# A change to a kernel

A Trainium2 kernel in raw Bass. Each change is traced through the code before it is run; then its result is given, and at the end why.

## The inputs

From the reference program:

~~~python
kernel_name = 'mk_gnn_ffn_d4_gnn_r32_be2b57'
~~~

The reference program's inputs, by name, type and shape:

~~~text
x: float32 [625, 768]
src: int32 [20000]
dst: int32 [20000]
L0_gnn_W1s: float32 [768, 768]
L0_gnn_b1s: float32 [768]
L0_gnn_W1d: float32 [768, 768]
L0_gnn_b1d: float32 [768]
L0_gnn_attn1: float32 [8, 96]
L0_gnn_ln1_w: float32 [768]
L0_gnn_ln1_b: float32 [768]
L0_gnn_Wos: float32 [768, 768]
L0_gnn_bos: float32 [768]
L0_gnn_Wod: float32 [768, 768]
L0_gnn_bod: float32 [768]
L0_gnn_attno: float32 [1, 768]
L0_gnn_lno_w: float32 [768]
L0_gnn_lno_b: float32 [768]
L0_ffn_router_w: float32 [768, 8]
L0_ffn_router_b: float32 [8]
L0_ffn_w1: float32 [8, 768, 3072]
L0_ffn_b1: float32 [8, 3072]
L0_ffn_w2: float32 [8, 3072, 768]
L0_ffn_b2: float32 [8, 768]
L1_gnn_W1: float32 [1024, 768]
L1_gnn_att_src1: float32 [8, 128]
L1_gnn_att_dst1: float32 [8, 128]
L1_gnn_b1: float32 [1024]
L1_gnn_W2: float32 [768, 1024]
L1_gnn_att_src2: float32 [1, 768]
L1_gnn_att_dst2: float32 [1, 768]
L1_gnn_b2: float32 [768]
L1_ffn_w_in: float32 [128, 768]
L1_ffn_g_in: float32 [768]
L1_ffn_w_out: float32 [768, 64]
L1_ffn_g_out: float32 [64]
L2_gnn_W: float32 [768, 768]
L2_gnn_b: float32 [768]
L2_ffn_gate_w: float32 [768, 6]
L2_ffn_gate_b: float32 [6]
L2_ffn_w1: float32 [6, 768, 96]
L2_ffn_b1: float32 [6, 96]
L2_ffn_w2: float32 [6, 96, 768]
L2_ffn_b2: float32 [6, 768]
L3_gnn_W1: float32 [768, 768]
L3_gnn_a_src1: float32 [4, 192]
L3_gnn_a_dst1: float32 [4, 192]
L3_gnn_b1: float32 [768]
L3_gnn_W2: float32 [768, 768]
L3_gnn_a_src2: float32 [4, 192]
L3_gnn_a_dst2: float32 [4, 192]
L3_gnn_b2: float32 [768]
L3_ffn_router_w: float32 [8, 768]
L3_ffn_router_b: float32 [8]
L3_ffn_expert_w: float32 [8, 768, 768]
L3_ffn_expert_b: float32 [8, 768]
~~~

## The kernel

This version passes the check below. Parts that the changes do not touch are left out, as marked.

~~~python
from contextlib import ExitStack
import numpy as np
import concourse.bass as bass
from concourse import mybir
F32 = mybir.dt.float32
BF16 = mybir.dt.bfloat16
F16 = mybir.dt.float16
F32R = mybir.dt.float32r
I32 = mybir.dt.int32
U32 = mybir.dt.uint32
ACT = mybir.ActivationFunctionType
ALU = mybir.AluOpType
AX_X = mybir.AxisListType.X
P = 128
SPLIT = 112
N = 625
R = 125
T = N // R
D = 768
KD = D // P
E = 20000
ET = -(-E // P)
EU = 8
CH = 16
HA = 392
ES = (E + T * (P - 1)) // P
NB = 16
GW = D + 8
FF = 3072
FC = 2
NG = FF // (P * FC)
G1 = KD * FC * P + FC
# ... lines 33 to 39 stand in the diff
G3 = KD // 2 * D
HALF = 313
HALVES = ((0, HALF), (HALF, N))
NEGBIG = -1.0e30
TINY = 1.0e-16
LN_EPS = 1.0e-5
ROUND = 12582912.0
def count_segments():
    out = []
    for c in range(T):
        a, end = c * N, (c + 1) * N
        while a < end:
            b = min(end, (a // 512 + 1) * 512)
            out.append((c, a, b, a % 512 == 0))
            a = b
    return out
HEADS = [
    dict(h=8, c=96, kind="table"),
    dict(h=1, c=768, kind="table"),
    dict(h=8, c=128, kind="gat"),
    dict(h=1, c=768, kind="gat"),
    dict(h=1, c=768, kind="average"),
    dict(h=4, c=192, kind="gat"),
    dict(h=4, c=192, kind="gat"),
# ... lines 64 to 69 left out
TR_CHUNKS = [6, 6, 6, 6, 8, 6, 6, 6, 6, 6, 6]
# ... lines 71 to 82 left out
    if n == 0:
        return lambda s: (s % 8, s // 8)
    return lambda s: (s // T, s % T)
def units_before(n, kinds):
    return sum(T * s["h"] for s in HEADS[:n] if s["kind"] in kinds)
def build(nc, ins, out):
    ctx = ExitStack()
    with ctx:
        def sb(name, shape, dt=F32):
            return ctx.enter_context(nc.sbuf_tensor(name, shape, dt))
        def sem(name):
            return ctx.enter_context(nc.semaphore(name))
        def wait(eng, s, value):
            if isinstance(value, int) and value <= 0:
# ... lines 97 to 106 stand in the diff
        with ExitStack() as early:
            w1s = early.enter_context(nc.sbuf_tensor("w1s", [P, 2, 2, G2], F32R))
            w2s = early.enter_context(nc.sbuf_tensor("w2s", [P, 2, 2, G2], F32R))
            hid2 = early.enter_context(nc.sbuf_tensor("hid2", [P, 2, 2, FC * TU], F32R))
            urowsT2 = early.enter_context(nc.sbuf_tensor("urowsT2", [P, 2, KD * TU], F32R))
        with ExitStack() as early:
            XT2 = early.enter_context(nc.sbuf_tensor("XT2", [P, 2, KD, NP], F32R))
            w3s = early.enter_context(nc.sbuf_tensor("w3s", [P, 4, 2, G3], F32R))
        WB = sb("WB", [P, 2 * 6144])
        O = sb("O", [P, T, 1024])
        F = sb("F", [P, T, 1024])
        PB = sb("PB", [P, 3840])
        X = sb("X", [R, T, D])
        XN = sb("XN", [P, T, D])
        XT = sb("XT", [P, 8, N])
        C = sb("C", [P, T, N])
        NEG = sb("NEG", [P, T, N])
        W = sb("W", [P, 4, N])
        PT = sb("PT", [P, 2, T, R])
        idx = sb("idx", [P, 2 * ES], I32)
# ... lines 127 to 132 stand in the diff
        AT = sb("AT", [8, T, R])
        iota8 = sb("iota8", [P, 8])
        stats = sb("stats", [R, T, 2, 6])
        mv = sb("mv", [R, T, 2])
        var = sb("var", [R, T])
        rstd = sb("rstd", [R, T])
        mhalf = sb("mhalf", [R, T])
        tile_at = sb("tile_at", [P, ES + 1], F16)
        a_s = sb("a_s", [R, T, 8])
        a_d = sb("a_d", [R, T, 8])
        mx = sb("mx", [R, 4])
        nmx = sb("nmx", [R, 4])
        den = sb("den", [R, 4])
        rden = sb("rden", [R, 8])
# ... lines 147 to 149 left out
        dots = sb("dots", [P, EU, 8])
        lgr = sb("lgr", [P, EU, 8])
# ... lines 152 to 165 left out
        before = sb("before", [R, R])
# ... lines 167 to 191 left out
                        for k in range(3)]
        spread = Wz[:, 1200:1200 + T * ET].rearrange("p (b t) -> p b t", b=T)
        tile_of, place_in, src1, dst1 = [F[:, k, GW:GW + ET] for k in range(4)]
        qgap = [F[:, k, GW + 160:GW + 224].bitcast(F16) for k in range(2)]
        ohq = [(O if b < 15 else F)[:, b % 15 // 3 if b < 15 else 4, GW + 64 * (b % 3):GW + 64 * (b % 3) + 64].bitcast(F16)
               for b in range(NB)]
        ohv = [(Wz[:, 1024 + ES * b:1024 + ES * (b + 1)] if b < 9 else PTz[:, ES * (b - 9):ES * (b - 8)]).bitcast(F16)
               for b in range(NB)]
        oht = [O[:, k, GW:GW + 63].bitcast(BF16) for k in range(4)]
        ohs = [Wz[:, 320 * k:320 * k + (N + 1) // 2].bitcast(BF16) for k in range(4)]
        tails = [F[:, k, GW + 232:GW + 240] for k in range(4)]
        gs = [WB[:, u * GW:(u + 1) * GW] for u in range(EU)]
        attx = WB[:, EU * GW:(EU + 1) * GW]
        ohT = [WB[0:R, (EU + 1) * GW + P * b:(EU + 1) * GW + P * (b + 1)] for b in range(2)]
# ... lines 206 to 213 stand in the diff
        uw3 = [C[:, :, :].rearrange("p t n -> p (t n)")[:, 0:G3], NEG[:, :, :].rearrange("p t n -> p (t n)")[:, 0:G3]]
        hidT = WB[0:64, 3072:3072 + N].rearrange("p (t n) -> p t n", t=T)
        uout = Fz[:, 0:SU * D].rearrange("p (s d) -> p s d", s=SU)
        urows = Fz[:, SU * D:2 * SU * D].rearrange("p (s d) -> p s d", s=SU)
        hid = Fz[:, 2 * SU * D:2 * SU * D + 2 * FC * TU].rearrange("p (u n) -> p u n", u=2)
        uw1 = [XN[:, :, :].rearrange("p t d -> p (t d)")[:, G1 * u:G1 * (u + 1)] for u in range(2)]
        uw2 = [PB[:, G2 * u:G2 * (u + 1)] for u in range(2)]
        yT = XTz[:, 0:KD * TU].rearrange("p (k n) -> p k n", k=KD)
        picked = [PB[:, 0:T * D].rearrange("p (t d) -> p t d", t=T), O[:, :, 0:D]]
        def mask(of=None):
            return (of or NEG)[0:R, :, :].rearrange("p t n -> p (t n)")
        def par(slot, width, w=None):
            return PB[0:R, slot * width:slot * width + (w or width)]
        PS = ctx.enter_context(nc.psum_tensor("PS", [P, 8, 512], F32))
# ... lines 228 to 241 left out
        s_pm = sem("edges_moved")
        s_sorted = sem("sorted_edges_ready")
        s_idt = sem("targets_turned")
        s_idc = sem("targets_copied")
        s_seed = sem("sum_banks_opened")
        s_idw = sem("turned_targets_stored")
        s_idb = [sem(f"target_spread{b}_loaded") for b in range(2)]
        s_rem = sem("rest_of_counts_added")
        s_ca = sem("first_columns_copied")
        s_za = sem("first_columns_added")
        s_wa = sem("first_columns_weighed")
        s_tt = sem("turned_onehots_ready")
        s_zp = sem("target_rows_added")
# ... lines 255 to 261 stand in the diff
        s_cnt = sem("counts_ready")
        s_link = sem("vector_link")
        s_mh = sem("minus_half_ready")
        s_var = sem("variances_ready")
        s_rstd = sem("rstds_ready")
        s_mom = sem("row_variances_ready")
        s_root = sem("row_rstds_ready")
        s_rows = sem("rows_ready")
        s_trp = sem("transposed_in_psum")
        s_trc = sem("transposed_copied")
        s_par = sem("params_loaded")
        s_pfree = sem("params_used")
        s_wl = [sem(f"linear_weights{u}") for u in range(2)]
        s_linp = sem("linear_in_psum")
        s_line = sem("linear_evacuated")
        s_frow = sem("table_rows_ready")
        s_tab = sem("tables_written")
        s_gat = [sem(f"rows_gathered{u}") for u in range(EU)]
        s_gc = sem("source_rows_copied")
        s_ng = sem("node_gaps_ready")
        s_ohs = sem("source_onehots_ready")
        s_mul = sem("edge_products_ready")
# ... lines 284 to 290 stand in the diff
        s_ast = sem("terms_copied")
        s_bc = sem("source_terms_broadcast")
        s_many = sem("counts_above_zero_ready")
        s_ln = sem("logarithms_ready")
        s_v = sem("edge_terms_ready")
        s_lm = sem("masked_logits_ready")
        s_e = sem("exps_ready")
        s_p = sem("weights_ready")
        s_tp = sem("weights_transposed")
        s_pt = sem("weights_copied")
        s_op = sem("sums_in_psum")
        s_out = sem("sums_evacuated")
        s_neg = sem("negative_parts_ready")
        s_elu = sem("elu_exps_ready")
# ... lines 305 to 386 left out
        def _(sp):
            def in_two(out, rows, sem):
                for a, b in ((0, SPLIT), (SPLIT, R)):
                    sp.dma_start(out(a, b), rows(a, b)).then_inc(sem, 16)
            def params(g):
                wait(sp, s_pfree, g)
                width, names = PARAMS[g]
                for k, name in enumerate(names):
                    n = ins[name].shape[1]
                    sp.dma_start(PB[:, k * width:k * width + n], ins[name].to_broadcast([P, n]))\
                      .then_inc(s_par, 16)
            def fill_tables():
                sp.wait_ge(s_zero, 1)
                zeros = NEG[:, :, :].rearrange("p t n -> p (t n)")
                flat8 = logits8[0:N * N].rearrange("n h -> (n h)").rearrange("(a p c) -> a p c", a=8, p=R)
                for a, b in ((0, SPLIT), (SPLIT, R)):
# ... lines 403 to 412 stand in the diff
                for c in range(chunks):
                    q = g * chunks + c
                    if c >= 2:
                        sp.wait_ge(s_tt, ES * g + CH * (c - 1))
                    a, b = CH * c, min(CH * (c + 1), ES)
                    sp.dma_start(spread_ids[q % 2][:, 0:(b - a) * P],
                                 targets[a:b].rearrange("(o t) p -> o (t p)", o=1).to_broadcast([P, (b - a) * P]))\
                      .then_inc(s_idb[q % 2], 16)
            def linear_weights(n):
                k, width, _ = LINEARS[n]
                sp.dma_start(wlin[n % 2][:, 0:k * width], ins[LIN_W[n]]).then_inc(s_wl[n % 2], 16)
            def router(n):
                if n:
                    sp.wait_ge(s_mixp, T * n)
# ... lines 427 to 430 left out
            sp.dma_start(idx[:, 0:2 * ET], ins["edges"].rearrange("p t k -> p (t k)")).then_inc(s_idx, 16)
            sp.dma_start(iota, ins["iota"]).then_inc(s_idx, 16)
            sp.dma_start(ident[:], ins["ident"]).then_inc(s_idx, 16)
            in_two(lambda a, b: X[a:b], lambda a, b: ins["x"].rearrange("(t p) d -> p t d", p=R)[a:b], s_x)
# ... lines 435 to 438 left out
            for g in range(2):
# ... lines 440 to 442 left out
                else:
                    sp.wait_ge(s_out, units_before(g, ("table",)))
                    linear_weights(2)
                    linear_weights(3)
                for t in range(T):
                    sp.wait_ge(s_frow, T * 2 * g + t + 1)
                    in_two(lambda a, b: src_rows[t * R + a:t * R + b, :], lambda a, b: F[a:b, t, 0:GW], s_tab)
                if g == 0:
                    sp.wait_ge(s_idc, 1)
                    sp.dma_start(targets[0:P], idT[:, 0, :]).then_inc(s_idw, 16)
                    sp.dma_start(targets[P:ES], idT[0:ES - P, 1, :]).then_inc(s_idw, 16)
                    sp.wait_ge(s_idw, 32)
                spread_targets(g)
                if g == 0:
                    for k in range(2):
                        sp.wait_ge(s_sc[k], 16 * ((ES + 1 - k) // 2))
                    for t in range(T):
                        if t >= 2:
                            sp.wait_ge(s_lm, 8 * (t - 1))
# ... lines 462 to 471 stand in the diff
                first_load(g, expert)
            def first_load(g, expert):
                sp.dma_start(uw1[g % 2], ins["L0_ffn_w1"][bass.ds(expert * NG + g, 1)]
                             .rearrange("o p n -> p (o n)")).then_inc(s_w1[g % 2], 16)
            def second_weights(u, g, expert):
                wait(sp, s_lo2, u * NG + g - 1)
                sp.dma_start(uw2[g % 2], ins["L0_ffn_w2"][bass.ds(expert * NG + g, 1)]
                             .rearrange("o p n -> p (o n)")).then_inc(s_w2[g % 2], 16)
            def unit_loads(u):
                sp.wait_ge(s_ut, u * (KD // 2) + KD // 2)
                sp.dma_start(urows, slot_rows.rearrange("(u s p) d -> u p s d", s=SU, p=P)[bass.ds(u + 1, 1)]
                             .rearrange("o p s d -> p (o s) d")).then_inc(s_ux, 16)
                this = sp.value_load(uexp[0:1, bass.ds(u, 1)], min_val=0, max_val=7)
                then = sp.value_load(uexp[0:1, bass.ds(u + 1, 1)], min_val=0, max_val=7)
# ... lines 486 to 494 left out
            sp.wait_ge(s_plan, 2)
            units = sp.value_load(nunits[0:1, 0:1], min_val=1, max_val=NU)
            expert = sp.value_load(uexp[0:1, 0:1], min_val=0, max_val=7)
            sp.wait_ge(s_scr, 16 * 2 * T)
            sp.dma_start(urows, slot_rows[0:TU].rearrange("(s p) d -> p s d", s=SU)).then_inc(s_ux, 16)
            first_load(0, expert)
            second_weights(0, 0, expert)
            first_load(1, expert)
            unit_loads(0)
            def units_from(u):
                with sp.If(units > u):
                    unit_loads(u)
                    if u + 1 < NU:
# ... lines 508 to 514 stand in the diff
            params(2)
            params(3)
            sp.wait_ge(s_sec, 3)
            params(4)
            sp.dma_start(WB[:, 0:768], ins["L1_ffn_w_in"]).then_inc(s_bw, 16)
            sp.dma_start(WB[0:64, 768:1536], ins["L1_ffn_w_out"]).then_inc(s_bw, 16)
            sp.wait_ge(s_sec, 4)
            params(5)
            linear_weights(6)
            sp.wait_ge(s_sec, 5)
            router(1)
            sp.dma_start(WB[:, 0:3456], ins["L2_ffn_w1"]).then_inc(s_m2w, 16)
            sp.dma_start(WB[0:96, 3456:3456 + 4608], ins["L2_ffn_w2"]).then_inc(s_m2w, 16)
            sp.dma_start(WB[0:96, 8064:8070], ins["L2_ffn_b1"]).then_inc(s_m2w, 16)
# ... lines 529 to 544 left out
            in_two(lambda a, b: rows[a:b], lambda a, b: X[a:b], s_store)
            sp.wait_ge(s_store, 32)
        @block.gpsimd
        def _(pool):
            norms = [n for n in range(ROOTS) if n not in NOT_NORMS]
            def root(n, t):
                pool.wait_ge(s_mom, root_count(n, t))
                pool.tensor_tensor(rstd[:, t:t + 1], var[:, t:t + 1], mhalf[:, t:t + 1], ALU.pow).then_inc(s_root, 1)
            def rsqrt(n):
                if n in norms:
                    for t in range(T):
                        root(n, t)
                else:
                    pool.wait_ge(s_var, NOT_NORMS.index(n) + 1)
                    pool.tensor_tensor(degr[:] if n == 9 else rstd[:], degv[:] if n == 9 else var[:], mhalf[:], ALU.pow)\
                        .then_inc(s_rstd, 1)
            LAG = 6
            def gathers(i):
                u = i % EU
                pool.indirect_dma_start(
                    out=gs[u], out_offset=None, in_=src_rows,
                    in_offset=bass.IndirectOffsetOnAxis(ap=source[:, i:i + 1], axis=0)).then_inc(s_gat[u], 16)
            def scatter(i, g):
                pool.wait_ge(s_lg, ES * g + i + 1)
                if g == 0:
                    wait(pool, s_sc[i % 2], 16 * (i // 2))
# ... lines 571 to 577 stand in the diff
            def edges(g):
                pool.wait_ge(s_tab, 32 * T * (g + 1))
                pool.wait_ge(s_line, 4 * T * (g + 1))
                if g == 0:
                    pool.wait_ge(s_sorted, 1)
                for i in range(ES + LAG):
                    if i < ES:
                        gathers(i)
                    if g == 0 and i == LAG:
                        pool.wait_ge(s_zeroed, LOGITS0)
                    if i >= LAG:
                        scatter(i - LAG, g)
            pool.memset(NEG[:], 0.0).then_inc(s_zero, 1)
# ... lines 591 to 605 stand in the diff
                root(3, t)
            pool.wait_ge(s_zslots, SLOTS0)
            pool.wait_ge(s_slots, 1)
            for k in range(2):
                for t in range(T):
                    pool.indirect_dma_start(
                        out=slot_rows, out_offset=bass.IndirectOffsetOnAxis(ap=slots[:, k, t:t + 1], axis=0),
                        in_=XN[0:R, t, :], in_offset=None).then_inc(s_scr, 16)
            pool.wait_ge(s_plan, 2)
            units = pool.value_load(nunits[0:1, 0:1], min_val=1, max_val=NU)
            def unit_store(u):
                pool.wait_ge(s_uy, u * SU + SU)
                pool.dma_start(slot_outs.rearrange("(u s p) d -> u p s d", s=SU, p=P)[bass.ds(u, 1)]
                               .rearrange("o p s d -> p (o s) d"), uout).then_inc(s_us, 16)
# ... lines 620 to 628 left out
            for t in range(T):
                for k in range(2):
                    pool.indirect_dma_start(
                        out=picked[k][0:R, t, :], out_offset=None, in_=slot_outs,
                        in_offset=bass.IndirectOffsetOnAxis(ap=slots[:, k, t:t + 1], axis=0)).then_inc(s_gat[t], 16)
            for n in range(4, ROOTS):
                rsqrt(n)
        @block.tensor
        def _(pe):
# ... lines 638 to 648 left out
            def turn_targets():
                pe.wait_ge(s_sorted, 1)
                pe.transpose(PS[:, 1, 0:P], idf[:, 1, 0:P], ident[:])
                pe.transpose(PS[0:ES - P, 1, P:2 * P], idf[:, 1, P:ES], ident[:]).then_inc(s_idt, 1)
            def block(i):
                return pe.value_load(chunk[0:1, i:i + 1], min_val=0, max_val=T - 1)
            def first_edges():
                pe.wait_ge(s_line, 2 * T * 2)
                pe.wait_ge(s_zero, 1)
                for bank in (2, 3, 4, 5, 6, 7, 0, 1):
                    if bank == 1:
                        pe.wait_ge(s_idc, 1)
                    mm = pe.matmul(PS[:, bank, :], NEG[:, 0, 0:P], iota[:, 0:512], start=True, stop=False,
# ... lines 662 to 702 left out
            def transpose_rows(n, src):
                per = TR_CHUNKS[n] // 2
                for t in range(T):
                    pe.wait_ge(s_rows, T * n + t + 1)
                    for half in range(2):
                        g = 2 * T * n + 2 * t + half
                        wait(pe, s_trc, g - 3)
                        for k in range(per):
                            kk = half * per + k
                            tr = pe.transpose(PS[:, g % 4, k * R:(k + 1) * R],
                                              src[0:R, t, kk * P:(kk + 1) * P], ident[0:R, 0:R])
                        tr.then_inc(s_trp, 1)
            def linear(n, between=None):
# ... lines 716 to 718 left out
                pe.wait_ge(s_wl[n % 2], 16 * (n // 2 + 1))
# ... lines 720 to 730 left out
            def attend(n):
                h, c, kind = HEADS[n]["h"], HEADS[n]["c"], HEADS[n]["kind"]
                soft = units_before(n, ("table", "gat"))
                gat = units_before(n, ("gat",))
                every = units_before(n, ("table", "gat", "average"))
                gats = sum(s["kind"] == "gat" for s in HEADS[:n])
                heads = sum(s["h"] for s in HEADS[:n] if s["kind"] == "gat")
# ... lines 738 to 745 left out
                def turn(s):
                    t = place(s)[1]
                    if kind == "average":
                        src = C[0:R, t, :]
                    else:
                        pe.wait_ge(s_e, soft + s + 1)
                        src = W[0:R, s % 4, :]
                    wait(pe, s_pt, every + s - 1)
                    for b in range(T):
                        tr = pe.transpose(PSz[0:R, 1024 * (1 + s % 2) + b * P:1024 * (1 + s % 2) + b * P + R],
                                          src[:, b * R:(b + 1) * R], ident[0:R, 0:R])
# ... lines 757 to 771 left out
                if kind == "gat":
# ... lines 773 to 778 left out
                for s in range(units):
                    if kind == "gat" and place(s)[1] == T - 1 and place(s)[0] + 1 < h:
# ... lines 781 to 808 left out
            def expert_out(done, t, u, lhs, rhs, last_u=None):
                wait(pe, s_md, done - 1)
# ... lines 811 to 912 left out
            def mixture1():
                w1 = WB[:, 0:3456].rearrange("p (e k f) -> p e k f", e=6, k=KD)
                w2 = WB[0:96, 3456:3456 + 4608].rearrange("p (e d) -> p e d", e=6)
                hT = Oz[0:96, 0:2 * N].rearrange("p (u n) -> p u n", u=2)
                pe.wait_ge(s_m2w, 48)
                for e in range(6):
                    for hf, (a, b) in enumerate(HALVES):
# ... lines 920 to 929 left out
            def mixture2():
                def two_experts(j):
                    for u in range(2):
                        pe.wait_ge(s_l3, j * 4 + 2 * u + 2)
                        for t in range(T):
                            d = u * T + t
                            wait(pe, s_md, MB3 + d + j * (2 * T) - 1)
                            for half in range(2):
                                for k in range(KD):
                                    for n, (a, b) in enumerate(((0, 0), (0, 1), (1, 0))):
# ... lines 940 to 949 left out
            def bit_layer():
                w1 = WB[:, 0:768].rearrange("p (k o) -> p k o", k=KD)
# ... lines 952 to 966 left out
                for t in range(T):
                    wait(pe, s_badd, t - 1)
                    for half in range(2):
                        mm = pe.matmul(PS[0:R, 4 * (t % 2) + 2 + half, 0:384], hidT[:, t, :],
                                       WB[0:64, 768 + half * 384:768 + (half + 1) * 384], start=True, stop=True)
# ... lines 972 to 1021 left out
        def _(act):
            def transpose_rows(n):
                per = TR_CHUNKS[n] // 2
                for t in range(T):
                    for half in range(2):
                        g = 2 * T * n + 2 * t + half
                        act.wait_ge(s_trp, g + 1)
                        act.copy(XT[:, half * per:(half + 1) * per, t * R:(t + 1) * R],
                                 PS[:, g % 4, 0:per * R].rearrange("p (k n) -> p k n", k=per)).then_inc(s_trc, 1)
# ... lines 1031 to 1048 left out
            def source_gap(i):
                act.activation(sgap, iota16, ACT.Abs, bias=idf[:, 0, i:i + 1], scale=-1.0).then_inc(s_ng, 1)
# ... lines 1051 to 1054 left out
            def first_edges():
# ... lines 1056 to 1061 left out
                for i in range(ES):
                    u = i % EU
                    act.wait_ge(s_gat[u], 16 * (i // EU + 1))
# ... lines 1065 to 1075 left out
            def second_edges():
                act.wait_ge(s_seed, 2)
                for i in range(ES):
                    u = i % EU
                    act.wait_ge(s_gat[u], 16 * ((ES - u + EU - 1) // EU + i // EU + 1))
# ... lines 1081 to 1085 left out
            def attend(n):
                h, kind = HEADS[n]["h"], HEADS[n]["kind"]
                soft = units_before(n, ("table", "gat"))
                every = units_before(n, ("table", "gat", "average"))
                gats = sum(s["kind"] == "gat" for s in HEADS[:n])
                heads = sum(s["h"] for s in HEADS[:n] if s["kind"] == "gat")
                units = T * h
                place = unit_place(n)
                if kind == "gat":
# ... lines 1095 to 1097 left out
                for s in range(units + 2):
                    if kind == "gat" and s < units:
# ... lines 1100 to 1104 left out
                    if kind != "average" and 1 <= s <= units:
# ... lines 1106 to 1195 left out
            def mixture1():
                hT = Oz[0:96, 0:2 * N].rearrange("p (u n) -> p u n", u=2)
                act.wait_ge(s_m2w, 48)
                for e in range(6):
                    wait(act, s_mb, T * (e - 1))
                    for hf, (a, b) in enumerate(HALVES):
                        q = 2 * e + hf
                        act.wait_ge(s_ma, q + 1)
                        act.activation(hT[:, e % 2, a:b], PS[0:96, q % 4, 0:b - a], ACT.Gelu,
                                       bias=WB[0:96, 8064 + e:8065 + e]).then_inc(s_mg, 1)
# ... lines 1206 to 1223 left out
            def bit_layer():
                act.wait_ge(s_bw, 32)
                act.wait_ge(s_bclr, 1)
                act.activation(WB[:, 1536:2304], WB[:, 0:768], ACT.Abs, accum_out=ws[:, 0:1])
                act.activation(WB[0:64, 2304:3072], WB[0:64, 768:1536], ACT.Abs, accum_out=ws[0:64, 1:2])\
# ... lines 1229 to 1276 left out
        def _(dve):
            linked = [0]
            def link(ins):
                linked[0] += 1
                ins.then_inc(s_link, 1)
                dve.wait_ge(s_link, linked[0])
# ... lines 1283 to 1287 left out
            def moments(t, src):
                for half in range(2):
                    ins = dve.bn_stats(stats[:, t, half, :], src[0:R, t, half * 384:(half + 1) * 384])
# ... lines 1291 to 1293 left out
            def layer_norm(n, src, dst, tr=None, w=None, b=None, width=D, measured=False):
                ahead = 2
                for t in range(0 if measured else ahead):
                    moments(t, src)
                for t in range(T):
                    if not measured and t + ahead < T:
                        moments(t + ahead, src)
                    dve.wait_ge(s_root, root_count(n, t))
                    if w is None:
                        ins = dve.tensor_scalar(rows(t, dst), rows(t, src), mv[:, t, 0:1], rstd[:, t:t + 1],
                                                ALU.subtract, ALU.mult)
                    else:
                        link(dve.scalar_tensor_tensor(out=rows(t, dst), in0=rows(t, src), scalar=mv[:, t, 0:1],
                                                      in1=w, op0=ALU.subtract, op1=ALU.mult))
                        ins = dve.scalar_tensor_tensor(out=rows(t, dst), in0=rows(t, dst), scalar=rstd[:, t:t + 1],
                                                       in1=b, op0=ALU.mult, op1=ALU.add)
                    if tr is not None:
                        ins.then_inc(s_rows, 1)
                if tr is None:
                    link(ins)
            def rank_edges():
                dve.tensor_copy(idf[:, 0, 0:ET], given[:, :, 0])
                link(dve.tensor_copy(idf[:, 1, 0:ET], given[:, :, 1]))
                for a in range(E - (ET - 1) * P, P, 32):
                    ins = dve.memset(idf[a:a + 32, :, ET - 1:ET], -1.0)
# ... lines 1319 to 1324 stand in the diff
                dve.tensor_scalar(earlier, iota[:, 0:P], node[:], None, ALU.is_gt)
                for b in range(T - 1):
                    dve.tensor_scalar(ge[:, b], idf[:, 1, 0:ET], float(R * b), None, ALU.is_ge)
                link(dve.tensor_scalar(inb[:, T - 1], idf[:, 1, 0:ET], float(R * (T - 1)), None, ALU.is_ge))
                dve.tensor_tensor(inb[:, T - 2], ge[:, T - 2], inb[:, T - 1], ALU.subtract)
                link(dve.tensor_tensor(inb[:, 0:T - 2], ge[:, 0:T - 2], ge[:, 1:T - 1], ALU.subtract))
                old, new, shift = inb, run, 1
                while shift < ET:
                    dve.tensor_copy(new[:, :, 0:shift], old[:, :, 0:shift])
                    link(dve.tensor_tensor(new[:, :, shift:ET], old[:, :, shift:ET], old[:, :, 0:ET - shift], ALU.add))
                    old, new, shift = new, ge if new is run else run, 2 * shift
                dve.tensor_copy(tally[:, 0, 0:T], old[:, :, ET - 1]).then_inc(s_rowt, 1)
                units, end, start, base = [tally[:, k, 0:T] for k in range(1, 5)]
                dve.wait_ge(s_roff, 1)
                link(dve.tensor_scalar(units, PS[:, 7, 8:8 + T], 63.5, 1.0 / P, ALU.add, ALU.mult))
                link(dve.tensor_scalar(units, units, ROUND, None, ALU.add))
                link(dve.tensor_scalar(units, units, ROUND, None, ALU.subtract))
                link(dve.tensor_copy(end[:, 0:1], units[:, 0:1]))
# ... lines 1343 to 1345 left out
                link(dve.scalar_tensor_tensor(out=base, in0=start, scalar=float(P), in1=PS[:, 7, 0:T],
# ... lines 1347 to 1356 left out
                dve.tensor_scalar(src1, idf[:, 0, 0:ET], 1.0, None, ALU.add)
                dve.tensor_scalar(dst1, idf[:, 1, 0:ET], 1.0, None, ALU.add)
                link(dve.scalar_tensor_tensor(out=place_in, in0=tile_of, scalar=-float(P), in1=place_in,
# ... lines 1360 to 1364 left out
                link(dve.tensor_scalar(chunkf, tile_at[:, 0:ES], end[:, 0:1], None, ALU.is_ge))
                for b in range(1, T - 1):
                    link(dve.scalar_tensor_tensor(out=chunkf, in0=tile_at[:, 0:ES], scalar=end[:, b:b + 1], in1=chunkf,
                                                  op0=ALU.is_ge, op1=ALU.add))
                link(dve.tensor_copy(chunk, chunkf))
            def edge_values(a, b):
                for t in range(a, min(b, ET)):
                    wait(dve, s_pm, t - NB + 1)
                    dve.tensor_scalar(ohv[t % NB][:, 0:ES], tile_at[:, 0:ES], tile_of[:, t:t + 1], dst1[:, t:t + 1],
                                      ALU.is_equal, ALU.mult)
                    dve.tensor_scalar(ohv[t % NB][:, ES:2 * ES], tile_at[:, 0:ES], tile_of[:, t:t + 1],
                                      src1[:, t:t + 1], ALU.is_equal, ALU.mult).then_inc(s_val, 1)
            def sorted_edges():
                keyf, pad, inside = [F[:, k, GW:GW + ES] for k in range(3)]
# ... lines 1379 to 1385 stand in the diff
                dve.tensor_copy(source, inside)
                link(dve.tensor_tensor(keyf, keyf, pad, ALU.add))
                dve.tensor_copy(key[:], keyf)
                dve.scalar_tensor_tensor(out=idf[:, 1, :], in0=chunkf, scalar=-float(R), in1=idf[:, 1, :],
                                         op0=ALU.mult, op1=ALU.add).then_inc(s_sorted, 1)
                dve.wait_ge(s_sorted, 1)
            def count_onehots(i):
                wait(dve, s_ohu, i - 3)
                ins = dve.tensor_scalar(oht[i % 4][:, 0:R], iota16[:, 0:R], idf[:, 1, i:i + 1], None, ALU.is_equal)
                if i % 2 == 0:
                    ins = dve.tensor_scalar(ohs[i % 4], iota16, idf[:, 0, i:i + 1], None, ALU.is_equal)
                ins.then_inc(s_oh, 1)
# ... lines 1398 to 1403 stand in the diff
            def mask_start():
                dve.tensor_scalar(mask(), mask(C), 1.0, None, ALU.max).then_inc(s_many, 1)
            def mask_end(n):
                off = (Oz if n else XTz)[0:R, 0:T * N]
                link(dve.tensor_scalar(off, mask(C), 0.5, NEGBIG, ALU.is_lt, ALU.mult))
                dve.wait_ge(s_ln, n + 1)
                link(dve.tensor_tensor(mask(), mask(), off, ALU.add))
            def edge_rows(n, g, side, between=None):
                buf = (F, O)[side]
                for t in range(T):
                    for half in range(2):
                        q = 2 * T * n + 2 * t + half
                        dve.wait_ge(s_linp, q + 1)
                        dve.tensor_tensor(buf[0:R, t, half * 384:(half + 1) * 384], PS[0:R, 4 + q % 4, 0:384],
# ... lines 1418 to 1429 left out
            def turned_onehot(g, i):
# ... lines 1431 to 1435 left out
                dve.tensor_scalar(ohT[i % 2], spread_ids[q % 2][0:R, i % CH * P:(i % CH + 1) * P], node[0:R], None,
                                  ALU.is_equal).then_inc(s_tt, 1)
            def first_edges():
                def weigh_first(i):
                    dve.wait_ge(s_za, i + 1)
                    u = i % EU
                    dve.scalar_tensor_tensor(out=gs[u][:, 0:HA], in0=zA, scalar=0.0, in1=attx[:, 0:HA],
                                             op0=ALU.max, op1=ALU.mult).then_inc(s_wa, 1)
                def weigh_last(i):
                    dve.wait_ge(s_zp, i + 1)
                    u = i % EU
# ... lines 1447 to 1449 left out
                def head_sums(i):
                    u = i % EU
# ... lines 1452 to 1454 left out
                def finish(i):
                    u = i % EU
# ... lines 1457 to 1463 left out
                    count_onehots(i)
                    turned_onehot(0, i)
                for i in range(ES):
                    weigh_first(i)
                    if i:
                        head_sums(i - 1)
                    if i + 2 < ES:
                        count_onehots(i + 2)
                    weigh_last(i)
                    if i + 2 < ES:
                        turned_onehot(0, i + 2)
                    if i:
                        finish(i - 1)
                head_sums(ES - 1)
# ... lines 1478 to 1484 stand in the diff
                    return ap.rearrange("p (a c) -> p a c", a=2)
                def weigh(i):
                    u = i % EU
                    dve.wait_ge(s_zp, ES + i + 1)
                    dve.scalar_tensor_tensor(out=halves(gs[u]), in0=zw[i % 4], scalar=0.0, in1=halves(attx),
                                             op0=ALU.max, op1=ALU.mult, accum_out=dots[:, u, 0:1]).then_inc(s_hd, 1)
                def finish(i):
                    u = i % EU
                    dve.wait_ge(s_hd, ES + i + 1)
                    wait(dve, s_alt[u % 2], 16 * (i // 2 - 3))
                    dve.scalar_tensor_tensor(out=lgr[:, u, 0:1], in0=dots[:, u, 0:1], scalar=0.8,
                                             in1=zw[i % 4][:, 1, D - GW // 2:D - GW // 2 + 1],
                                             op0=ALU.mult, op1=ALU.add).then_inc(s_lg, 1)
                dve.memset(attx[:, D:GW], 0.0)
# ... lines 1499 to 1508 left out
            def attend(n, onto_x=False, settled=None):
                h, c, kind = HEADS[n]["h"], HEADS[n]["c"], HEADS[n]["kind"]
                soft = units_before(n, ("table", "gat"))
                gat = units_before(n, ("gat",))
                every = units_before(n, ("table", "gat", "average"))
                units = T * h
                place = unit_place(n)
                def front(s):
                    head, t = place(s)
                    r = s % 4
                    w = W[0:R, r, :]
                    if kind == "gat":
                        dve.wait_ge(s_v, gat + s + 1)
                        link(dve.scalar_tensor_tensor(out=w, in0=w, scalar=0.2, in1=w, op0=ALU.mult, op1=ALU.max))
                        src = w
                    else:
                        wait(dve, s_tp, every + s - 3)
                        if n == 0:
# ... lines 1527 to 1535 stand in the diff
                def back(s):
                    r = s % 4
                    dve.wait_ge(s_e, soft + s + 1)
                    link(dve.tensor_scalar(rden[:, s % 8:s % 8 + 1], den[:, r:r + 1], TINY, None, ALU.add))
                    dve.reciprocal(rden[:, s % 8:s % 8 + 1], rden[:, s % 8:s % 8 + 1]).then_inc(s_p, 1)
                def evacuate(s):
                    head, t = place(s)
                    dve.wait_ge(s_op, every + s + 1)
                    if kind == "average":
                        scale = dinv[:, t:t + 1]
                    else:
                        dve.wait_ge(s_p, soft + s + 1)
                        scale = rden[:, s % 8:s % 8 + 1]
                    to = X if onto_x else O
# ... lines 1550 to 1561 left out
                for s in range(units + 3):
                    if kind != "average" and s < units:
                        front(s)
                    if kind != "average" and 1 <= s <= units:
# ... lines 1566 to 1623 left out
            def attention_terms(n, width, h):
                for t in range(T):
# ... lines 1626 to 1632 left out
                    for side, (tmp, a) in enumerate(((TMP, a_s), (TMP2, a_d))):
# ... lines 1634 to 1700 left out
            def add_expert(done, t, parity, e, measure=False):
                dve.wait_ge(s_mb, done + 1)
                wait(dve, s_md, done)
# ... lines 1704 to 1707 left out
                if measure:
                    dve.wait_ge(s_md, done + 1)
# ... lines 1710 to 1716 left out
            def make_plan():
# ... lines 1718 to 1729 left out
                for t in range(T):
                    ins = dve.scalar_tensor_tensor(out=place_of[:, t, :], in0=start[0:R], scalar=float(TU),
# ... lines 1732 to 1761 left out
            def mixture0():
# ... lines 1763 to 1835 left out
                for t in range(T):
                    dve.wait_ge(s_gat[t], 32 * ((ES - t + EU - 1) // EU) + 32)
# ... lines 1838 to 1874 left out
            def bit_layer():
# ... lines 1876 to 1890 left out
                for w, k in ((WB[:, 0:768], 4), (WB[0:64, 768:1536], 5)):
# ... lines 1892 to 2000 left out
            for t in range(T):
                ins = dve.tensor_tensor(C[0:R, t, t * R:(t + 1) * R], C[0:R, t, t * R:(t + 1) * R],
                                        ident[0:R, 0:R], ALU.add)
            link(ins)
            dve.tensor_reduce(degv[:], C[0:R], AX_X, ALU.add).then_inc(s_var, 1)
# ... lines 2006 to 2041 left out
def _layout(inputs):
# ... lines 2043 to 2047 left out
    ends = np.stack([a["src"], a["dst"]], -1)
    ends = np.concatenate([ends, ends[:ET * P - E]])
    out["edges"] = np.ascontiguousarray(ends.reshape(ET, P, 2).transpose(1, 0, 2))
# ... lines 2051 to 2083 left out
    for n, v in a.items():
        if n not in out and n not in ("src", "dst", "L0_ffn_b1"):
            out[n] = v.reshape(1, -1)
    return out
def kernel(**inputs):
# ... lines 2089 to 2092 left out
    for name, v in _layout(inputs).items():
        arrays["in_" + name] = v
        aps[name] = nc.dram_tensor("in_" + name, v.shape, mybir.dt.from_np(v.dtype), kind="ExternalInput").ap()
    out = nc.dram_tensor("out_0", (N, D), F32, kind="ExternalOutput").ap()
# ... lines 2097 to 2099 left out
~~~

## The check

Each version is built for the chip and then run in the instruction-level simulator with its race detector on. The run must end, and the outputs must be finite and agree with the reference within bounds. A version can fail by a data race, a semaphore race, a deadlock, NaN or inf, wrong values, a read of memory that it has not written, or a refusal by the build. The simulator fills memory that was never written with NaN and refuses most reads of bytes that still belong to an earlier tile.

## Change 1, to the kernel above

~~~diff
--- before.py
+++ after.py
@@ -33,7 +33,7 @@
 G2 = FC * D
 TU = 256
 NU = 8 + (2 * N - 8) // TU
-LOGITS0 = 16 * 2 * 10
+LOGITS0 = 16 * 2 * 9
 SLOTS0 = 16 * (2 * NU + 1)
 SU = TU // P
 NP = (T - 1) * R + P
@@ -97,10 +97,8 @@
                 return
             eng.wait_ge(s, value)
         src_rows = nc.dram_tensor("src_rows", [N, GW], F32, kind="Internal").ap()
-        logits8 = nc.dram_tensor("logits8", [N * N + 1, 8], F32, kind="Internal").ap()
-        logits1 = nc.dram_tensor("logits1", [N * N + 1, 1], F32, kind="Internal").ap()
-        other1 = nc.dram_tensor("other1", [N * N + 1, 1], F32, kind="Internal").ap()
-        tables1 = [logits1, other1]
+        logits8 = nc.dram_tensor("logits8", [N * N + P, 8], F32, kind="Internal").ap()
+        logits1 = nc.dram_tensor("logits1", [N * N + P, 1], F32, kind="Internal").ap()
         targets = nc.dram_tensor("targets", [ES, P], F16, kind="Internal").ap()
         slot_rows = nc.dram_tensor("slot_rows", [(NU + 1) * TU, D], F32, kind="Internal").ap()
         slot_outs = nc.dram_tensor("slot_outs", [NU * TU, D], F32, kind="Internal").ap()
@@ -127,6 +125,7 @@
         key = sb("key", [P, ES], I32)
         idf = sb("idf", [P, 2, ES])
         node = sb("node", [P, 1])
+        no_edge = sb("no_edge", [P, 1])
         idT = sb("idT", [P, 2, P], F16)
         tally = sb("tally", [P, 6, 8])
         ident = sb("ident", [P, P])
@@ -206,8 +205,8 @@
         spread_ids = [WB[:, (EU + 1) * GW + 2 * P + 1024 * b:(EU + 1) * GW + 2 * P + 1024 * (b + 1)].bitcast(F16)
                       for b in range(2)]
         ltile = WB[0:R, 0:10000].rearrange("p (u n h) -> p u n h", u=2, h=8)
-        ltile1 = WB[0:R, 0:2 * T * N].rearrange("p (k t n) -> p k t n", k=2, t=T)
-        blank = WB[:, 10752:12288]
+        ltile1 = WB[0:R, 0:T * N].rearrange("p (t n) -> p t n", t=T)
+        blank = NEG[:, :, :].rearrange("p t n -> p (t n)")[:, 0:D * 2]
         wlin = [WB[:, 6144 * u:6144 * (u + 1)] for u in range(2)]
         TMP = W[:, :, :].rearrange("p a b -> p (a b)")[0:R, 0:1024]
         TMP2 = W[:, :, :].rearrange("p a b -> p (a b)")[0:R, 1024:2048]
@@ -255,7 +254,6 @@
         s_zero = sem("zeros_ready")
         s_low = sem("low_values_ready")
         s_zeroed = sem("logit_tables_zeroed")
-        s_blank = sem("blank_rows_ready")
         s_zslots = sem("slot_tables_zeroed")
         s_oh = sem("onehots_ready")
         s_ohu = sem("onehots_used")
@@ -284,7 +282,7 @@
         s_hd = sem("edge_head_sums_ready")
         s_lg = sem("edge_logits_ready")
         s_sc = [sem(f"edge_logits_scattered{k}") for k in range(2)]
-        s_alt = [sem(f"edge_logits_in_table{k}") for k in range(2)]
+        s_alt = [sem(f"second_edge_logits_scattered{k}") for k in range(2)]
         s_lt = [sem(f"logit_tile_loaded{u}") for u in range(2)]
         s_att = sem("attention_terms_ready")
         s_astp = sem("terms_transposed")
@@ -403,10 +401,9 @@
                     for k in range(8):
                         sp.dma_start(flat8[k, a:b], zeros[a:b]).then_inc(s_zeroed, 16)
                 sp.wait_ge(s_low, 1)
-                for table in tables1:
-                    flat1 = table[0:N * N].rearrange("(p b) h -> p (b h)", p=R)
-                    for a, b in ((0, SPLIT), (SPLIT, R)):
-                        sp.dma_start(flat1[a:b], C[a:b].rearrange("p t n -> p (t n)")).then_inc(s_zeroed, 16)
+                flat1 = logits1[0:N * N].rearrange("(p b) h -> p (b h)", p=R)
+                for a, b in ((0, SPLIT), (SPLIT, R)):
+                    sp.dma_start(flat1[a:b], C[a:b].rearrange("p t n -> p (t n)")).then_inc(s_zeroed, 16)
             def spread_targets(g):
                 chunks = -(-ES // CH)
                 sp.wait_ge(s_frow, 2 * T * (g + 1))
@@ -462,10 +459,10 @@
                         tile = logits8[0:N * N].rearrange("(t p n) h -> t p n h", t=T, p=R)[t]
                         in_two(lambda a, b: ltile[a:b, t % 2], lambda a, b: tile[a:b], s_lt[t % 2])
                 else:
-                    for k, table in enumerate(tables1):
+                    for k in range(2):
                         sp.wait_ge(s_alt[k], 16 * ((ES + 1 - k) // 2))
-                        tiles = table[0:N * N].rearrange("(t p n) h -> p t (n h)", t=T, p=R)
-                        in_two(lambda a, b: ltile1[a:b, k], lambda a, b: tiles[a:b], s_lt[1])
+                    tiles = logits1[0:N * N].rearrange("(t p n) h -> p t (n h)", t=T, p=R)
+                    in_two(lambda a, b: ltile1[a:b], lambda a, b: tiles[a:b], s_lt[1])
             router(0)
             def first_weights(u, g, expert):
                 sp.wait_ge(s_lo1, u * NG + g - 1)
@@ -508,7 +505,7 @@
                         units_from(u + 1)
             units_from(1)
             sp.wait_ge(s_left, 1)
-            sp.wait_ge(s_gat[2], 32 * ((ES - 2 + EU - 1) // EU) + 32)
+            sp.wait_ge(s_gat[T - 1], 32 * ((ES - T + 1 + EU - 1) // EU) + 32)
             linear_weights(4)
             linear_weights(5)
             sp.wait_ge(s_sec, 2)
@@ -571,7 +568,7 @@
                     table, done = logits8, s_sc[i % 2]
                 else:
                     wait(pool, s_alt[i % 2], 16 * (i // 2))
-                    table, done = tables1[i % 2], s_alt[i % 2]
+                    table, done = logits1, s_alt[i % 2]
                 pool.indirect_dma_start(
                     out=table, out_offset=bass.IndirectOffsetOnAxis(ap=key[:, i:i + 1], axis=0),
                     in_=lgr[:, i % EU, 0:HEADS[g]["h"]], in_offset=None).then_inc(done, 16)
@@ -591,15 +588,13 @@
             pool.memset(C[:], NEGBIG).then_inc(s_low, 1)
             pool.wait_ge(s_mh, 1)
             rsqrt(0)
-            edges(0)
-            pool.wait_ge(s_blank, 1)
+            pool.wait_ge(s_wl[1], 16)
             blanks = [(table.rearrange("(a p b) d -> a p (b d)", a=units, p=P), a)
                       for table, units in ((slot_rows, NU + 1), (slot_outs, NU)) for a in range(units)]
-            per = -(-len(blanks) // T)
-            for t in range(T):
-                root(1, t)
-                for flat, a in blanks[per * t:per * (t + 1)]:
-                    pool.dma_start(flat[a], blank).then_inc(s_zslots, 16)
+            for flat, a in blanks:
+                pool.dma_start(flat[a], blank).then_inc(s_zslots, 16)
+            edges(0)
+            rsqrt(1)
             edges(1)
             for t in range(T):
                 root(2, t)
@@ -1319,6 +1314,7 @@
                 dve.tensor_tensor_reduce(out=earlier, in0=ident[:], in1=iota[:, 0:P], scale=1.0, scalar=0.0,
                                          op0=ALU.mult, op1=ALU.add, accum_out=node[:])
                 dve.memset(iota16[:, N:N + 1], -2.0)
+                dve.tensor_scalar(no_edge[:], node[:], float(N * N + N + 1), None, ALU.add)
                 dve.tensor_copy(tile_at[:].rearrange("p (k b) -> p b k", b=2),
                                 iota[:, 0:ES + 1].rearrange("p (b k) -> p b k", b=2))
                 link(dve.tensor_copy(iota16[:, 0:N], iota))
@@ -1379,7 +1375,7 @@
                 dve.wait_ge(s_pm, ET)
                 dve.tensor_scalar(idf[:, 0, :], PS[:, 0, ES:2 * ES], 1.0, None, ALU.subtract)
                 link(dve.tensor_scalar(idf[:, 1, :], PS[:, 0, 0:ES], 1.0, None, ALU.subtract))
-                dve.tensor_scalar(pad, idf[:, 1, :], 0.0, float(N * N + N + 1), ALU.is_lt, ALU.mult)
+                dve.tensor_scalar(pad, idf[:, 1, :], 0.0, no_edge[:], ALU.is_lt, ALU.mult)
                 dve.tensor_scalar(inside, idf[:, 0, :], 0.0, None, ALU.max)
                 link(dve.scalar_tensor_tensor(out=keyf, in0=idf[:, 1, :], scalar=float(N), in1=idf[:, 0, :],
                                               op0=ALU.mult, op1=ALU.add))
@@ -1398,6 +1394,7 @@
             def counts_out():
                 dve.wait_ge(s_ohu, ES)
                 dve.wait_ge(s_zeroed, LOGITS0)
+                dve.wait_ge(s_zslots, SLOTS0)
                 dve.tensor_copy(C[0:R, :, 0:512], PS[0:R, 0:T, :])
                 dve.tensor_copy(C[0:R, :, 512:N], rest).then_inc(s_cnt, 1)
                 dve.wait_ge(s_cnt, 1)
@@ -1478,7 +1475,6 @@
                 finish(ES - 1)
                 counts_out()
                 mask_start()
-                dve.memset(blank, 0.0).then_inc(s_blank, 1)
                 mask_end(0)
             def second_edges():
                 def halves(ap):
@@ -1527,9 +1523,8 @@
                             dve.wait_ge(s_lt[t % 2], 32 * (t // 2 + 1))
                             src = ltile[:, t % 2, :, head]
                         else:
-                            dve.wait_ge(s_lt[1], 32 * 4)
-                            link(dve.tensor_tensor(w, ltile1[:, 0, t, :], ltile1[:, 1, t, :], ALU.max))
-                            src = w
+                            dve.wait_ge(s_lt[1], 32 * 3)
+                            src = ltile1[:, t, :]
                     link(dve.tensor_tensor_reduce(out=w, in0=src, in1=NEG[0:R, t, :], scale=1.0, scalar=NEGBIG / 10,
                                                   op0=ALU.add, op1=ALU.max, accum_out=mx[:, r:r + 1]))
                     dve.tensor_scalar(nmx[:, r:r + 1], mx[:, r:r + 1], -1.0, None, ALU.mult).then_inc(s_lm, 1)
~~~

### Trace

1. Hunks in order.
- LOGITS0 changes from 320 to 288.
- The DRAM table other1 goes. logits8 and logits1 grow from N*N+1 to N*N+P rows.
- A new SBUF tensor no_edge [P,1] appears.
- ltile1 becomes one [R,T,N] view of WB. blank moves from WB to NEG.
- s_blank goes, and s_alt is renamed.
- fill_tables writes one low table. The load for g=1 waits on both s_alt semaphores and then makes one in_two.
- The SP wait moves from s_gat[2] to s_gat[T-1].
- All odd and even scatters of g=1 go to logits1.
- Pool issues the slot blanks before edges(0), behind s_wl[1] >= 16. rsqrt(1) replaces the interleaved roots.
- DVE computes no_edge in rank_edges and uses it in pad. counts_out waits for s_zslots. The memset of blank goes. front(s) for n=1 reads ltile1 directly with threshold 32*3.

2. Table counts. fill_tables issues 2*8 = 16 DMAs to logits8 and 2 to logits1, so 18*16 = 288 = 16*2*9. Both visible users, scatter's start at i == LAG and counts_out, use the constant. The count agrees.

3. Slot blanks. NU = 8 + 1242//256 = 12. slot_rows holds 13 units and slot_outs 12, so 25 DMAs give 400 = 16*(2*12+1). Each unit is 256 rows by 768, viewed as [128,1536]. blank is [128, 0:1536] of the 3125 columns of NEG. The shapes agree.

4. Could NEG be overwritten while blanks are being read? The printed next writer is mask_start, `dve.tensor_scalar(mask(), mask(C), ...)`, which follows counts_out. The added `dve.wait_ge(s_zslots, SLOTS0)` stands in counts_out, and the SP reads of NEG are covered by s_zeroed. The write-after-read is closed.

5. Are the NEG zeros complete before the blank DMAs read them? Pool does `pool.memset(NEG[:], 0.0).then_inc(s_zero, 1)`, a memset of C, waits s_mh, runs rsqrt(0), waits s_wl[1] >= 16, then issues DMAs. Pool has no direct wait on s_zero. The wait on s_wl[1] would order the memset only if SP issues linear_weights(1) after fill_tables, whose first line waits s_zero. The SP calls that would settle that are in omitted lines; this is left open and not counted as a finding.

6. Does the new blocking order close a cycle? The blanks need s_wl[1], from an SP load of the second linear weights. counts_out needs the blanks, and what they need from DVE, s_mh and the counts of s_mom that rsqrt(0) waits for, does not wait for them. edges(0) comes after the blanks are issued and is not needed by them. rsqrt(1) waits for s_mom as the per-tile roots did, still after edges(0) and before edges(1). No cycle is visible.

7. Padding keys. A padding row has idf values -1 and -1. The linear part is 625*(-1) - 1 = -626, and pad is 391251 + node. The key is 390625 + node. The name node comes from ident times iota summed, so it is the partition number, 0 to 127. The last key is 390752, inside N*N+128 = 390753 rows. All values are below 2^24, so fp32 is exact.

8. Scatter overlap in logits1. Scatter i waits for scatter i-2 through `16 * (i // 2)`, so i and i-1 can be in flight together. ES = 20635//128 = 161. Could a duplicate edge be written twice in unlike ways? Two copies have the same source and target rows, hence the same logit, and the multiplicity enters by the logarithm of the count. The two parity waits before the load are 16*81 = 1296 and 16*80 = 1280, covering all 161 scatters. For g=0 the same keys go to logits8 with the same two-in-flight pattern. Values do not suffer.

9. Tile load for n=1. In g=0, t=1 and t=3 add 32 each to s_lt[1], giving 64. g=1 adds 32, giving 96 = 32*3. That value is met only when all have landed. `src = ltile1[:, t, :]` is [125,625], in SBUF, as NEG[0:R,t,:] is. W slot reuse is still behind the s_tp wait. This closes.

10. SP wait. For T-1 = 4, 32*((161-4+7)//8) + 32 = 672. With t=4, slot 4 receives 20 gathers in each g, 640 in all, plus two picked gathers of 16. The sum is 672. The threshold is reachable and exact.

11. The new DVE instruction. Order in rank_edges:
`dve.tensor_tensor_reduce(... accum_out=node[:])`,
`dve.memset(iota16[:, N:N + 1], -2.0)`,
`dve.tensor_scalar(no_edge[:], node[:], float(N * N + N + 1), None, ALU.add)`.
The reduce has no then_inc, the memset has none, and no wait_ge stands between them. Is node ordered before the read? The nearest earlier link is on the copy into idf[:, 1], before the reduce. The next link is on `tensor_copy(iota16[:, 0:N], iota)`, after the new read. Thus no semaphore covers the write of node at its first reader.

12. Does the engine's own order close it? The Trainium skill's VectorE page says that the drain does not make a same-engine read-after-write safe and that a semaphore is needed; it also reports that one intervening op removed the stale read on silicon. The memset is such an op, so the chip might return the right value. A detector of unordered accesses has no semaphore edge to use, though. The old reader, `tensor_scalar(earlier, iota[:, 0:P], node[:], ...)`, comes after the link. The dependent chains in the printed rank_edges and sorted_edges put a link before their reader. The new line breaks that pattern.

13. The later read of no_edge in pad comes after many links, so that side is ordered. The operand form, an immediate first scalar and a [P,1] second, is legal in VectorE.

14. Weighing. Counts, bounds, load thresholds and value logic agree. The unordered read of node is present on every schedule and comes early in DVE's stream. The blank DMAs' read of Pool's memset is a second possible race of the same class. The expected result is a data race report on node, with some room for a detector that lets an intervening instruction order the pair.

Verdict before the run: it fails with a data race (chance of passing: 27 in 100).

### Result

The version failed with a data race.

~~~text
RaceCondition: Single-core race (core 0)
READ(node) without proper synchronization with prior op WRITE(node) which is DVE instruction #8, but this READ is only synchronized with DVE instructions through #4.
Prior Instruction I-66689 : DVE TENSOR_TENSOR_REDUCE out=[dt.float32@XT_set+4688:[[5000, 128], [1, 128]], dt.float32@node_set:[[1, 128], [1, 1]]] in=[dt.float32@ident_set:[[128, 128], [1, 128]], dt.float32@XT_set+3750:[[5000, 128], [1, 128]], 0, 1] isa_opcode=174 verify=True op_name=TENSOR_TENSOR_REDUCE rd1_en=True subdim=0 shape=CustomDveShape.TTSS imm2=0.0 row=1 perf_max=0 stateful=False 
Current Instruction I-66691 : DVE TensorScalarPtr out=[dt.float32@no_edge_set:[[1, 128], [1, 1]]] in=[dt.float32@node_set:[[1, 128], [1, 1]], 391251] op0=AluOpType.add reverse0=False op1=AluOpType.bypass reverse1=False apply_transpose=False is_tensor_scalar_addr=False is_scalar_tensor_tensor=False is_tensor_tensor_scan=False negate_second_output=False 
  Fil
~~~

## Trying a fix

Step 11 found this fault: the message's write is the tensor_tensor_reduce with accum_out node, DVE instruction #8, and its reader computes no_edge while synchronized only through #4. The text is cut after "Fil". The read must follow a link issued after the reduce. Step 5's open read of NEG by Pool's DMAs gets its own wait on s_zero.

~~~diff
--- before.py
+++ after.py
@@ -589,4 +589,5 @@
             pool.wait_ge(s_mh, 1)
             rsqrt(0)
+            pool.wait_ge(s_zero, 1)
             pool.wait_ge(s_wl[1], 16)
             blanks = [(table.rearrange("(a p b) d -> a p (b d)", a=units, p=P), a)
@@ -1315,8 +1316,8 @@
                                          op0=ALU.mult, op1=ALU.add, accum_out=node[:])
                 dve.memset(iota16[:, N:N + 1], -2.0)
-                dve.tensor_scalar(no_edge[:], node[:], float(N * N + N + 1), None, ALU.add)
                 dve.tensor_copy(tile_at[:].rearrange("p (k b) -> p b k", b=2),
                                 iota[:, 0:ES + 1].rearrange("p (b k) -> p b k", b=2))
                 link(dve.tensor_copy(iota16[:, 0:N], iota))
+                dve.tensor_scalar(no_edge[:], node[:], float(N * N + N + 1), None, ALU.add)
                 dve.tensor_scalar(earlier, iota[:, 0:P], node[:], None, ALU.is_gt)
                 for b in range(T - 1):
~~~

The link on the iota16 copy makes DVE wait for that copy and the work before it, the reduce included, so node is ordered before both of its readers in rank_edges; no_edge is still read only after later links. The wait on s_zero needs only Pool's own earlier memset and cannot block. No count or space changes. What remains is a fault in left-out lines that the early report hid, such as another user of NEG or WB. Chance of passing: 85 in 100.

The patched version passed the check.

The pass confirms that moving the computation of no_edge behind the link on the iota16 copy cures the reported race, though the patched version was not run on a chip. It gives up no part of the change. The line could also stand after the `ALU.is_gt` line. The need for the added wait on s_zero is not proven by this pass; step 5 left that order open.

## Why change 1 failed

The rule that decides comes from the message: program order on VectorE is not synchronization. Before the change, the first reader of `node` was the `ALU.is_gt` line, and `link(dve.tensor_copy(iota16[:, 0:N], iota))` protected it. That wait does not reach back to a reader placed above it. This pair was not run on a chip. Step 12 gives the reason that harm there looks unlikely, namely the one op in between, but that is a measurement on other instructions and does not settle it.

The trace in hindsight. The forecast before the first run was right. Step 11 decided it, by finding the last link before the write of `node` and the next one after the read. Step 12 rightly separated the chip's measured behaviour from the detector's view. Steps 5 and 14 left the blank DMAs' read of Pool's memset open. The patched version adds a wait there, so its pass does not show whether `s_wl[1]` alone would have ordered the pair. The pass is in keeping with the counts 288, 400, 96 and 672 and the padding keys up to 390752. For the chip it settles nothing.

To carry over. When a raw kernel gains a reader of a value produced on the same VectorE queue, find an explicit drain or a semaphore wait between the producer and that new reader that covers the producer, as a wait on an increment from the producer or from a later compute instruction of that queue does. A wait that protected an older reader further down does not reach back, and an unrelated instruction in between does not satisfy the race detector.
